# A change to a kernel

A Trainium2 kernel in raw Bass. Each change is traced through the code before it is run; then its result is given, and at the end why.

## The inputs

From the reference program:

~~~python
kernel_name = 'mk_rec_standalone_d1_rec_r8_b0fd76'
_drawn_inputs = setup_inputs
def setup_inputs(seed: int=0):
    np.random.seed(seed)
    _w = jnp.asarray
    def _rec_inputs():
        import jax
        import jax.numpy as jnp
        _rk = jax.random.key(seed)
        r_x = -0.000104943 + 0.999951 * jax.random.normal(jax.random.fold_in(_rk, 1), (512, 64, 768), jnp.float32)
        r_D = jax.random.randint(jax.random.fold_in(_rk, 2), (512,), 0, 4, jnp.int32)
        return (r_x, r_D)
    r_x, r_D = _rec_inputs()
    def _L0_rec_setup():
        import jax, jax.numpy as jnp
        import numpy as np
        B, L, DM, H, E, HD = (512, 64, 768, 4, 8, 384)
        EPS = 1e-05
        key = jax.random.key(seed)
        ks = jax.random.split(key, 10)
        s = lambda k, sh: jax.random.normal(k, sh, jnp.float32) * 0.02
        return dict(x=jax.random.normal(ks[0], (B, L, DM), jnp.float32), D=jax.random.randint(ks[1], (B,), 0, H), aw=s(ks[2], (DM,)), gW1=s(ks[3], (H, DM, HD)), gb1=jnp.zeros((H, HD), jnp.float32), gW2=s(ks[4], (H, HD, E)), gb2=jnp.zeros((H, E), jnp.float32), eW1=s(ks[5], (E, DM, DM)), eb1=jnp.zeros((E, DM), jnp.float32), bn1_g=jnp.ones((E, DM), jnp.float32), bn1_b=jnp.zeros((E, DM), jnp.float32), eW2=s(ks[6], (E, DM, HD)), eb2=jnp.zeros((E, HD), jnp.float32), bn2_g=jnp.ones((E, HD), jnp.float32), bn2_b=jnp.zeros((E, HD), jnp.float32), hW=s(ks[7], (H, HD, 2)), hb=jnp.zeros((H, 2), jnp.float32))
    _L0_rec_all = _L0_rec_setup()
    _L0_rec_in = {k: v for k, v in _L0_rec_all.items() if k in ('aw', 'gW1', 'gb1', 'gW2', 'gb2', 'eW1', 'eb1', 'bn1_g', 'bn1_b', 'eW2', 'eb2', 'bn2_g', 'bn2_b', 'hW', 'hb')}
    del _L0_rec_all
    return {'r_x': r_x, 'r_D': r_D, 'L0_rec_aw': _L0_rec_in['aw'], 'L0_rec_gW1': _L0_rec_in['gW1'], 'L0_rec_gb1': _L0_rec_in['gb1'], 'L0_rec_gW2': _L0_rec_in['gW2'], 'L0_rec_gb2': _L0_rec_in['gb2'], 'L0_rec_eW1': _L0_rec_in['eW1'], 'L0_rec_eb1': _L0_rec_in['eb1'], 'L0_rec_bn1_g': _L0_rec_in['bn1_g'], 'L0_rec_bn1_b': _L0_rec_in['bn1_b'], 'L0_rec_eW2': _L0_rec_in['eW2'], 'L0_rec_eb2': _L0_rec_in['eb2'], 'L0_rec_bn2_g': _L0_rec_in['bn2_g'], 'L0_rec_bn2_b': _L0_rec_in['bn2_b'], 'L0_rec_hW': _L0_rec_in['hW'], 'L0_rec_hb': _L0_rec_in['hb']}
def setup_inputs(seed=0):
    import zlib
    import numpy as np
    out = dict(_drawn_inputs(seed))
    spreads = {'L0_rec_gb1': (0.0, 0.8),
     'L0_rec_gb2': (0.0, 2.0),
     'L0_rec_eb1': (0.0, 0.8),
     'L0_rec_bn1_g': (1.0, 0.6),
     'L0_rec_bn1_b': (0.0, 0.8),
     'L0_rec_eb2': (0.0, 2.0),
     'L0_rec_bn2_g': (1.0, 0.6),
     'L0_rec_bn2_b': (0.0, 2.0),
     'L0_rec_hb': (0.0, 2.0)}
    factors = {'r_x': 8.0,
     'L0_rec_aw': 8.0,
     'L0_rec_gW1': 8.0,
     'L0_rec_gW2': 8.0,
     'L0_rec_eW1': 8.0,
     'L0_rec_eW2': 8.0,
     'L0_rec_hW': 2.767}
    for name, (base, spread) in spreads.items():
        noise = np.random.default_rng([zlib.crc32(name.encode()), seed]).standard_normal(out[name].shape)
        drawn = base * np.exp(spread * noise) if base else spread * noise
        out[name] = jnp.asarray(drawn.astype(out[name].dtype))
    for name, factor in factors.items():
        out[name] = (out[name] * factor).astype(out[name].dtype)
    return out
~~~

## The kernel

This version passes the check below. Parts that the changes do not touch are left out, as marked.

~~~python
from contextlib import ExitStack
import concourse.bass as bass
from concourse import mybir
F32 = mybir.dt.float32
F32R = mybir.dt.float32r
BF16 = mybir.dt.bfloat16
I32 = mybir.dt.int32
ALU = mybir.AluOpType
ACT = mybir.ActivationFunctionType
AX = mybir.AxisListType
P = 128
EPS = 1e-05
BN_SCALE = float((1.0 + EPS) ** -0.5)
CHUNK = 256
CG = 4
ROUND_TILES = 8
RING_ROUNDS = 4
BLOCK_ROUNDS = 8
RAW = 4
SPLIT = 3
AHEAD = 2
KU = 3
MT = 3
UNIT_COLS = MT * P
WIN = 30
LOW = 32
ZB = 4
IN_FLIGHT = 4
NATIVE = 3
THIRDS = 3
def rec_kernel(nc, x, D, aw, gW1, gb1, gW2, gb2, eW1, eb1, bn1_g, bn1_b, eW2, eb2, bn2_g, bn2_b, hW, hb, out):
    B, L, DM = x.shape
    H, _, HD = gW1.shape
    E = eW1.shape[0]
    KT = DM // P
    HT = HD // P
    NCH = B // CHUNK
    CB = CHUNK // P
    NBLK = B // P
    ROUNDS = NBLK * BLOCK_ROUNDS
# ... lines 41 to 45 left out
    with ExitStack() as ctx:
        def sb(name, shape, dt=F32):
            return ctx.enter_context(nc.sbuf_tensor(name, shape, dt))
        def psum(name, shape):
            return ctx.enter_context(nc.psum_tensor(name, shape, F32))
        def sem(name):
            return ctx.enter_context(nc.semaphore(name))
        PANELS = []
# ... lines 54 to 61 left out
        UNITS = [(c, kind, q, half) for c, kind, q in PANELS for half in range(2)]
        SLOTS = len(UNITS)
        PANEL_AT = {p: n for n, p in enumerate(PANELS)}
        def is_native(c, q):
            return c == 0 and q < NATIVE
        def panel_of(c, kind, q):
            return PANEL_AT[(c, kind, q)]
        def unit_of(c, kind, q, half):
            return 2 * PANEL_AT[(c, kind, q)] + half
        def is_split(u):
            c, kind, q, _ = UNITS[u]
            return kind != "c" or not is_native(c, q)
        SPLITS = []
        for u in range(SLOTS):
            SPLITS.append((SPLITS[-1] if SPLITS else 0) + is_split(u))
        SPLIT_UNITS = [u for u in range(SLOTS) if is_split(u)]
        def raw_slot(u):
            return (SPLITS[u] - 1) % RAW
        def split_slot(u):
            return (SPLITS[u] - 1) % SPLIT
        def tiles(panel, m):
            return MT * panel + m + 1
        SPLIT_EXPERTS = [(c, q) for c in range(NCH) for q in range(E) if not is_native(c, q)]
        SPLIT_EXPERT_AT = {e: n for n, e in enumerate(SPLIT_EXPERTS)}
        def h1_count(c, q, panel):
            return 2 * SPLIT_EXPERT_AT[(c, q)] + panel + 1
        def before_expert(c, q):
            if q:
                return c, q - 1
            return (c - 1, E - 1) if c else None
        def h1_slot(c, q, panel):
            at = unit_of(c, "ab"[panel], q, 1) + 2
            if panel == 0 and q and not is_native(c, q - 1):
                at = max(at, unit_of(c, "c", q - 1, 0) + 2)
            return min(at, unit_of(c, "c", q, panel) - 1)
# ... lines 97 to 100 left out
        ADD_SLOT = {unit_of(c, "c", q, 1) + 2: (c, q) for c in range(NCH) for q in range(E) if (c, q) != (NCH - 1, E - 1)}
        PICK_SLOT = {unit_of(c, "c", q, 0): (c, q) for c in range(NCH) for q in range(E)}
        def gate_at(c):
            return unit_of(c, "g", 0, 0)
        GATE_LOGITS, GATE_COPY, GATE_PICK, GATE_NORM, GATE_SET = (
            {gate_at(c) + n: c for c in range(NCH)} for n in (2 * H, 2 * H + 1, 2 * H + 2, 2 * H + 3, 2 * H + 4))
        HEAD_SLOT = gate_at(1) + 2 * H + 4
        FIRST_ROUNDS = CB * BLOCK_ROUNDS
        SLOT_THIRD = THIRDS * FIRST_ROUNDS + 1
        def to_score(third):
            return range(3 * third, min(3 * third + 3, ROUND_TILES))
        BLOCK_SLOT = {THIRDS * (BLOCK_ROUNDS * (b + 1) + 1) - SLOT_THIRD: b for b in range(CB, NBLK)}
# ... lines 113 to 134 left out
        with nc.sbuf_tensor("w2raw", [P, 2, KU, UNIT_COLS], F32) as w2raw:
# ... lines 136 to 142 left out
        gb2_bc = sb("gb2_bc", [P, H, E])
        hb_bc = sb("hb_bc", [P, H, 2])
# ... lines 145 to 165 left out
        gW2_rows, hW_rows = w2_flat[:, 0:P * E], w2_flat[:, P * E:P * (E + 2)]
        D_i, D_f = (w2_flat[0:NBLK, P * (E + n):P * (E + n + 1)] for n in (2, 3))
        hid_b = w2raw[:, :, :, :].rearrange("p a k n -> p (a k n)")[:, 0:KT * CHUNK].rearrange("p (t n) -> p t n", t=KT)
        prm = h1[:, 0, 0:2 * P].rearrange("p (a n) -> p a n", a=2)
        prm_rows = h2[:, 0, 0:2 * P].rearrange("p (a n) -> p a n", a=2)
        glogit = rows[:, 0:CHUNK]
        gsel = rows[:, CHUNK:CHUNK + CB * H * E].rearrange("p (b h e) -> p b h e", b=CB, h=H)
        feat_ps = psum("feat_ps", [P, 2, 512])
        z_ps = psum("z_ps", [P, ZB, 512])
# ... lines 175 to 180 left out
        prm_loaded = sem("prm_loaded")
# ... lines 182 to 187 left out
        zeroed = sem("zeroed")
# ... lines 189 to 192 left out
        params_ready = sem("params_ready")
        scored = sem("scored")
        summed = sem("summed")
        pen_ready = sem("pen_ready")
# ... lines 197 to 207 left out
        feat_turned = sem("feat_turned")
        feat_hi_ready = sem("feat_hi_ready")
        feat_ready = sem("feat_ready")
        hi_ready = sem("hi_ready")
        lo_ready = sem("lo_ready")
# ... lines 213 to 238 left out
        def x_count(r):
            return 16 * (r // RING_ROUNDS + 1)
        def wait_unit_used(eng, u):
            if u % 2 == 0:
                eng.wait_ge(half_used, u // 2 + 1)
            else:
                eng.wait_ge(z_ready, tiles(u // 2, MT - 1))
        def wait_loaded(eng, u):
            _, _, q, half = UNITS[u]
            if is_split(u):
                eng.wait_ge(w_loaded[raw_slot(u)], 16 * ((SPLITS[u] - 1) // RAW + 1))
            else:
                eng.wait_ge(w2_loaded[half], 16 * (q + 1))
        N1, N2 = E * KT, E * HT
        GW2_AT = 2 * P
        HW_AT = GW2_AT + H * HT * E
        D_AT = HW_AT + H * HT * 2
        PRM_LOADS = 12
        def hidden(head, m):
            return (h1, hid_b)[head // 2][:, HT * (head % 2) + m, :]
        def turned_feat(b, g):
            return (z_ps if b < CB else feat_ps)[:, g, 0:KU * P]
        block = ctx.enter_context(nc.Block())
        @block.sync
        def _(sp):
            def load_round(r):
                if r == FIRST_ROUNDS:
                    for u in range(AHEAD):
                        sp.wait_ge(w_loaded[u], 16)
                if r >= RING_ROUNDS:
                    sp.wait_ge(feat_added, r + 1 - RING_ROUNDS)
                for j in range(CG):
                    rr, jj = divmod(r * CG + j - IN_FLIGHT, CG)
                    if rr >= 0:
                        sp.wait_ge(x_loaded[rr % RING_ROUNDS][jj], x_count(rr))
                    b, rb = divmod(r, BLOCK_ROUNDS)
                    sp.dma_start(xring[:, r % RING_ROUNDS, j, :, :],
                                 x_v[b, rb, :, j, :, :]).then_inc(x_loaded[r % RING_ROUNDS][j], 16)
            for r in range(RING_ROUNDS):
                load_round(r)
            sp.wait_ge(zeroed, 1)
            for a, at, src in ((0, 0, eb1), (0, N1, bn1_g), (0, 2 * N1, eb2), (1, 0, bn1_b), (1, N1, bn2_g),
                               (1, N1 + N2, bn2_b), (1, N1 + 2 * N2, gb1)):
                src = src.rearrange("e (m p) -> (e m) p", p=P)
                sp.dma_start(prm_rows[at:at + src.shape[0], a, :], src).then_inc(prm_loaded, 16)
            sp.dma_start(D_i.bitcast(I32), D.rearrange("(b p) -> b p", p=P)).then_inc(prm_loaded, 16)
            sp.dma_start(gW2_rows, gW2.rearrange("h (m p) e -> (h m) (p e)", p=P)).then_inc(prm_loaded, 16)
            sp.dma_start(hW_rows, hW.rearrange("h (m p) c -> (h m) (p c)", p=P)).then_inc(prm_loaded, 16)
            sp.dma_start(gb2_bc[:, :, :], gb2.partition_broadcast(P)).then_inc(prm_loaded, 16)
            sp.dma_start(hb_bc[:, :, :], hb.partition_broadcast(P)).then_inc(prm_loaded, 16)
            for r in range(RING_ROUNDS, ROUNDS):
                load_round(r)
            sp.wait_ge(out_ready, NCH)
            sp.dma_start(out.rearrange("(b p) c -> p b c", p=P), out_sb[:, :, :]).then_inc(stored, 16)
            sp.wait_ge(stored, 16)
        @block.gpsimd
        def _(pool):
            nc.gpsimd.memset(ident[:, :], 0.0).then_inc(ident_zero, 1)
            pool.wait_ge(ident_zero, 1)
            nc.gpsimd.affine_select(out=ident[:, :], in_=ident[:, :], compare_op=ALU.not_equal, fill=1.0,
                                    base=0, pattern=[[-1, P]], channel_multiplier=1).then_inc(ident_ready, 1)
            for u in range(SLOTS):
                c, kind, q, half = UNITS[u]
                if u in (0, 2):
                    r = FIRST_ROUNDS - 1
                    pool.wait_ge(x_loaded[r % RING_ROUNDS][CG - 2 if u == 0 else CG - 1], x_count(r))
                ks = slice(KU * half, KU * half + KU)
                if kind == "g":
                    src = gW1_v[q, :, ks, :]
                elif kind == "c":
                    src = eW2_v[q, :, ks, :]
                else:
                    cols = UNIT_COLS * (kind == "b")
                    src = eW1_v[q, :, ks, cols:cols + UNIT_COLS]
                if is_split(u):
                    if SPLITS[u] > RAW:
                        pool.wait_ge(lo_ready, SPLITS[u] - RAW)
                    pool.dma_start(wraw[:, raw_slot(u), :, :], src).then_inc(w_loaded[raw_slot(u)], 16)
                else:
                    if q == 0:
                        pool.wait_ge(logits_ready, 1)
                    else:
                        wait_unit_used(pool, unit_of(c, "c", q - 1, half))
                    pool.dma_start(w2raw[:, half, :, :], src).then_inc(w2_loaded[half], 16)
        @block.scalar
        def _(act):
            act.dma_start(aw_bc[:, :], aw.partition_broadcast(P)).then_inc(aw_loaded, 16)
            def split_hi(u):
                if u >= SLOTS or not is_split(u):
                    return
                wait_loaded(act, u)
                if SPLITS[u] > SPLIT:
                    wait_unit_used(act, SPLIT_UNITS[SPLITS[u] - 1 - SPLIT])
                nc.scalar.activation(whi[:, split_slot(u), :, :], wraw[:, raw_slot(u), :, :],
                                     ACT.Copy).then_inc(hi_ready, 1)
            def sum_rows(r, ts):
                for t in ts:
                    j, i = divmod(t, 2)
                    if i == 0:
                        act.wait_ge(x_loaded[r % RING_ROUNDS][j], x_count(r))
                    at = r * ROUND_TILES + t
                    if at >= 2:
                        act.wait_ge(summed, at - 1)
                    if t == 0 and r >= 2:
                        act.wait_ge(mask_ready, r - 1)
                    nc.scalar.activation(copy_out[:, t % 2, :], xring[:, r % RING_ROUNDS, j, i, :], ACT.Copy,
                                         accum_out=rowsum[:, r % 2, t:t + 1]).then_inc(summed, 1)
            def softmax_exp(r):
                act.wait_ge(max_ready, r + 1)
                for h in range(2):
                    last = nc.scalar.activation(prob[0:ROUND_TILES, h, :], soft_ps[0:ROUND_TILES, L * h:L * h + L], ACT.Exp,
                                                bias=neg_max[:, r % 2, h:h + 1], accum_out=expsum[:, h:h + 1])
                last.then_inc(exp_ready, 1)
            def place_probs(r):
                act.wait_ge(prob_turned, r + 1)
                if r:
                    act.wait_ge(feat_added, r)
                for h in range(2):
                    p = slice(L * h, L * h + L)
                    last = nc.scalar.activation(pwin[p, :, WIN + h], soft_ps[p, P:P + ROUND_TILES], ACT.Copy)
                last.then_inc(pwin_ready, 1)
            def copy_rows(b):
                act.wait_ge(feat_added, (b + 1) * BLOCK_ROUNDS)
                nc.scalar.activation(rows[:, 0:DM // 2], feat_ps[:, 0, 0:DM // 2], ACT.Copy).then_inc(rows_a, 1)
            def features_hi(b, g):
                act.wait_ge(feat_turned, 2 * b + g + 1)
                c, j = divmod(b, CB)
                nc.scalar.activation(feat_hi[:, c, KU * g:KU * g + KU, P * j:P * j + P],
                                     turned_feat(b, g).rearrange("p (k n) -> p k n", k=KU),
                                     ACT.Copy).then_inc(feat_hi_ready, 1)
            def read_tile(panel, m, dest, col, scaled):
                act.wait_ge(z_ready, tiles(panel, m))
                src = z_ps[:, (MT * panel + m) % ZB, 0:CHUNK]
                if scaled:
                    ins = nc.scalar.activation(dest, src, ACT.Relu, bias=bias[:, col:col + 1], scale=scale[:, col:col + 1])
                else:
                    ins = nc.scalar.activation(dest, src, ACT.Relu, bias=bias[:, col:col + 1])
                ins.then_inc(z_read, 1)
            def read_h1(c, q, half, ms):
                panel = panel_of(c, "ab"[half], q)
                before = before_expert(c, q)
                if ms[0] == 0 and (q == 0 or before is not None):
                    if q == 0:
                        act.wait_ge(logits_ready, c + 1)
                    elif is_native(*before):
                        wait_unit_used(act, unit_of(before[0], "c", before[1], half))
                    else:
                        act.wait_ge(h1_ready, h1_count(*before, half))
                for m in ms:
                    t = MT * half + m
                    read_tile(panel, m, h1[:, t, :], KT * q + t, True)
            def read_h2(c, q, ms):
                if ms[0] == 0:
                    if q:
                        act.wait_ge(rep_added, E * c + q)
                    elif c:
                        act.wait_ge(rep_added, E * c)
                    else:
                        act.wait_ge(params_ready, 1)
                for m in ms:
                    read_tile(panel_of(c, "c", q), m, h2[:, m, :], N1 + HT * q + m, True)
            def read_gate(c, head, ms):
                if ms[0] == 0 and head % 2 == 0:
                    if not c:
                        act.wait_ge(params_ready, 1)
                    elif head == 0:
                        act.wait_ge(h1_ready, h1_count(c - 1, E - 1, 1))
                    else:
                        wait_unit_used(act, unit_of(c - 1, "c", E - 1, 1))
                for m in ms:
                    read_tile(panel_of(c, "g", head), m, hidden(head, m), N1 + N2 + HT * head + m, False)
            def read_panel(u, ms):
                c, kind, q, half = UNITS[u]
                if half == 0:
                    return
                if kind == "g":
                    read_gate(c, q, ms)
                elif kind == "c":
                    read_h2(c, q, ms)
                else:
                    read_h1(c, q, "ab".index(kind), ms)
            def gate_exp(c):
                act.wait_ge(gmax_ready, c + 1)
                for b in range(CB):
                    last = nc.scalar.activation(gexp[:, b, :], gl[:, b, :], ACT.Exp, bias=gmax[:, b:b + 1],
                                                accum_out=gsum[:, b:b + 1])
                last.then_inc(gexp_ready, 1)
            def head_exp(c):
                act.wait_ge(omax_ready, c + 1)
                for b in range(CB):
                    last = nc.scalar.activation(oexp[:, b, :], ol[:, b, :], ACT.Exp, bias=omax[:, b:b + 1],
                                                accum_out=osum[:, b:b + 1])
                last.then_inc(oexp_ready, 1)
            for r in range(FIRST_ROUNDS):
                sum_rows(r, range(0, 4))
                if r:
                    softmax_exp(r - 1)
                sum_rows(r, range(4, 5))
                if r == BLOCK_ROUNDS + 1:
                    copy_rows(0)
                sum_rows(r, range(5, 7))
                if r:
                    place_probs(r - 1)
                sum_rows(r, range(7, ROUND_TILES))
                if r == BLOCK_ROUNDS + 1:
                    for g in range(2):
                        features_hi(0, g)
            softmax_exp(FIRST_ROUNDS - 1)
            split_hi(0)
            place_probs(FIRST_ROUNDS - 1)
            split_hi(1)
            sum_rows(FIRST_ROUNDS, to_score(0))
            copy_rows(1)
            for g in range(2):
                features_hi(1, g)
            for s in range(SLOTS):
                r, third = divmod(SLOT_THIRD + s, THIRDS)
                if s - 1 in BLOCK_SLOT:
                    copy_rows(BLOCK_SLOT[s - 1])
                if r <= ROUNDS:
                    split_hi(s + AHEAD)
                if s:
                    read_panel(s - 1, (2,))
                if r > ROUNDS:
                    split_hi(s + AHEAD)
                if s - 2 in BLOCK_SLOT:
                    for g in range(2):
                        features_hi(BLOCK_SLOT[s - 2], g)
                if s in GATE_NORM:
                    gate_exp(GATE_NORM[s])
                ts = to_score(third) if r < ROUNDS else ()
                sum_rows(r, ts[:1])
                if third == 0 and FIRST_ROUNDS <= r - 2 < ROUNDS:
                    place_probs(r - 2)
                sum_rows(r, ts[1:2])
                if third == 1 and FIRST_ROUNDS < r <= ROUNDS:
                    softmax_exp(r - 1)
                sum_rows(r, ts[2:])
                read_panel(s, (0, 1))
                if s == HEAD_SLOT + 1:
# ... lines 479 to 482 left out
        def _(dve):
            links = [0]
            def link(ins):
                links[0] += 1
                ins.then_inc(link_dve, 1)
                dve.wait_ge(link_dve, links[0])
            nc.vector.memset(h2[:, :, :], 0.0).then_inc(zeroed, 1)
            nc.vector.memset(pwin[:, :, :], 0.0)
            nc.vector.memset(prob[:, :, :], 0.0)
# ... lines 492 to 496 left out
            def split_lo(u):
                if u >= SLOTS or not is_split(u):
                    return
                dve.wait_ge(hi_ready, SPLITS[u])
                nc.vector.tensor_tensor(wlo[:, split_slot(u), :, :], wraw[:, raw_slot(u), :, :],
                                        whi[:, split_slot(u), :, :].bitcast(F32), ALU.subtract).then_inc(lo_ready, 1)
            def score_tiles(r, ts):
                for t in ts:
                    j, i = divmod(t, 2)
                    if i == 0:
                        dve.wait_ge(x_loaded[r % RING_ROUNDS][j], x_count(r))
                    at = r * ROUND_TILES + t
                    if at >= 2:
                        dve.wait_ge(scored, at - 1)
                    nc.vector.tensor_tensor_reduce(
                        out=prod_out[:, t % 2, :], in0=xring[:, r % RING_ROUNDS, j, i, :], in1=aw_bc[:, :], scale=1.0,
                        scalar=0.0, op0=ALU.mult, op1=ALU.add, accum_out=score[:, r % 2, t:t + 1]).then_inc(scored, 1)
            def mask_scores(r):
                dve.wait_ge(summed, (r + 1) * ROUND_TILES)
                nc.vector.tensor_scalar(penalty[:, :], rowsum[:, r % 2, :], 0.0, -3e38, ALU.is_equal,
                                        ALU.mult).then_inc(pen_ready, 1)
                dve.wait_ge(pen_ready, r + 1)
                dve.wait_ge(scored, (r + 1) * ROUND_TILES)
                nc.vector.scalar_tensor_tensor(out=masked[:, r % 2, :], in0=penalty[:, :], scalar=3.0,
                                               in1=score[:, r % 2, :], op0=ALU.mult, op1=ALU.add).then_inc(mask_ready, 1)
            def softmax_max(r):
                dve.wait_ge(scores_turned, r + 1)
                nc.vector.tensor_reduce(neg_max[:, r % 2, :],
                                        soft_ps[0:ROUND_TILES, 0:P].rearrange("t (h l) -> t h l", h=2),
                                        AX.X, ALU.max, negate=True).then_inc(max_ready, 1)
            def softmax_norm(r):
                dve.wait_ge(exp_ready, r + 1)
                nc.vector.reciprocal(recip[:, :], expsum[:, :]).then_inc(recip_ready, 1)
                dve.wait_ge(recip_ready, r + 1)
                nc.vector.tensor_tensor(prob[0:ROUND_TILES, :, :], prob[0:ROUND_TILES, :, :],
                                        recip[:, :].unsqueeze(2).to_broadcast([ROUND_TILES, 2, L]),
                                        ALU.mult).then_inc(prob_ready, 1)
            def copy_rows(b):
                dve.wait_ge(feat_added, (b + 1) * BLOCK_ROUNDS)
                nc.vector.tensor_copy(rows[:, DM // 2:DM], feat_ps[:, 1, 0:DM // 2]).then_inc(rows_b, 1)
            def features_lo(b, g):
                dve.wait_ge(feat_hi_ready, 2 * b + g + 1)
                c, j = divmod(b, CB)
                ks = slice(KU * g, KU * g + KU)
                nc.vector.tensor_tensor(feat_lo[:, c, ks, P * j:P * j + P],
                                        turned_feat(b, g).rearrange("p (k n) -> p k n", k=KU),
                                        feat_hi[:, c, ks, P * j:P * j + P].bitcast(F32),
                                        ALU.subtract).then_inc(feat_ready, 1)
            def split_h1(c, q, half):
                n = SPLIT_EXPERT_AT[(c, q)]
# ... lines 547 to 561 left out
            def pick_gate(c, q):
                n = E * c + q
                if n:
                    dve.wait_ge(gate_bc_ready, n)
                nc.vector.tensor_copy(pick[:, :], sel[:, q:q + 1].to_broadcast([P, P])).then_inc(pick_ready, 1)
# ... lines 567 to 579 left out
            def add_last():
                c, q = NCH - 1, E - 1
                dve.wait_ge(gate_bc_ready, E * NCH)
                for m in range(HT):
                    dve.wait_ge(z_read, tiles(panel_of(c, "c", q), m))
                    nc.vector.tensor_tensor(h2[:, m, :], h2[:, m, :], gate_bc, ALU.mult).then_inc(last_gated, 1)
                    dve.wait_ge(last_gated, m + 1)
                    if m == 0:
                        dve.wait_ge(rep_added, E * NCH - 1)
                    nc.vector.tensor_tensor(rep[:, m, :], rep[:, m, :], h2[:, m, :], ALU.add).then_inc(last_added, 1)
            def head_pick(c):
                dve.wait_ge(out_logits, c + 1)
                for b in range(CB):
                    last = nc.vector.tensor_tensor(osel[:, b, :, :], out_ps[b].rearrange("p (h c) -> p h c", c=2),
                                                   hb_bc[:, :, :], ALU.add)
                link(last)
                link(nc.vector.tensor_tensor(osel[:, :, :, :], osel[:, :, :, :],
                                             head_is[:, CB * c:CB * c + CB, :].unsqueeze(3).to_broadcast([P, CB, H, 2]),
                                             ALU.mult))
                link(nc.vector.tensor_reduce(ol[:, :, :], osel[:, :, :, :].rearrange("p b h c -> p b c h"), AX.X, ALU.add))
                nc.vector.tensor_reduce(omax[:, :], ol[:, :, :], AX.X, ALU.max, negate=True).then_inc(omax_ready, 1)
            def head_norm(c):
                dve.wait_ge(oexp_ready, c + 1)
                link(nc.vector.reciprocal(orec[:, :], osum[:, :]))
                nc.vector.tensor_tensor(out_sb[:, CB * c:CB * c + CB, :], oexp[:, :, :],
                                        orec[:, :].unsqueeze(2).to_broadcast([P, CB, 2]),
                                        ALU.mult).then_inc(out_ready, 1)
            def gate_copy(c):
                dve.wait_ge(logits_ready, c + 1)
                for h in range(H):
                    rows_h = slice(32 * h, 32 * h + E)
                    last = nc.vector.tensor_copy(glogit[rows_h, :], logit_ps[rows_h, :])
                last.then_inc(gl_ready, 1)
            def gate_pick(c):
                dve.wait_ge(gl_turned, c + 1)
                for b in range(CB):
                    turned_b = turn_ps[:, P * b:P * b + P].rearrange("p (h e) -> p h e", h=H)
                    link(nc.vector.tensor_tensor(gsel[:, b, :, :], turned_b[:, :, 0:E], gb2_bc[:, :, :], ALU.add))
                    link(nc.vector.tensor_tensor(gsel[:, b, :, :], gsel[:, b, :, :],
                                                 head_is[:, CB * c + b, :].unsqueeze(2).to_broadcast([P, H, E]),
                                                 ALU.mult))
                    link(nc.vector.tensor_reduce(gl[:, b, :], gsel[:, b, :, :].rearrange("p h e -> p e h"),
                                                 AX.X, ALU.add))
                nc.vector.tensor_reduce(gmax[:, :], gl[:, :, :], AX.X, ALU.max, negate=True).then_inc(gmax_ready, 1)
            def gate_norm(c):
                dve.wait_ge(gexp_ready, c + 1)
                link(nc.vector.reciprocal(grec[:, :], gsum[:, :]))
                nc.vector.tensor_tensor(gate[:, :, :], gexp[:, :, :],
                                        grec[:, :].unsqueeze(2).to_broadcast([P, CB, E]),
                                        ALU.mult).then_inc(gate_ready, 1)
            def gate_set(c):
                dve.wait_ge(gate_turned, c + 1)
                if c:
                    dve.wait_ge(gate_bc_ready, E * c)
                nc.vector.tensor_copy(gateT[0:E, :], turn_ps[0:E, 0:CHUNK]).then_inc(gateT_hi_ready, 1)
                dve.wait_ge(gateT_hi_ready, c + 1)
                nc.vector.tensor_tensor(gateT[LOW:LOW + E, :], turn_ps[0:E, 0:CHUNK], gateT[0:E, :].bitcast(F32),
                                        ALU.subtract).then_inc(gateT_ready, 1)
            def set_params():
                dve.wait_ge(prm_turned, 1)
                nc.vector.tensor_copy(gW2_sb[:, :, :],
                                      turn_ps[:, GW2_AT:HW_AT].rearrange("p (e r) -> p r e", e=E))
                nc.vector.tensor_copy(hW_sb[:, :, :], turn_ps[:, HW_AT:D_AT].rearrange("p (c r) -> p r c", c=2))
                for h in range(H):
                    nc.vector.tensor_scalar(head_is[:, :, h], turn_ps[:, D_AT:D_AT + NBLK], float(h), None,
                                            ALU.is_equal)
                nc.vector.tensor_copy(prm[:, 0, 0:2 * N1 + N2], turn_ps[:, 0:2 * N1 + N2])
                nc.vector.tensor_copy(prm[:, 1, 0:N1 + 2 * N2 + H * HT],
                                      turn_ps[:, P:P + N1 + 2 * N2 + H * HT]).then_inc(prm_read, 1)
                dve.wait_ge(prm_read, 1)
                nc.vector.tensor_scalar(scale[:, 0:N1], prm[:, 0, N1:2 * N1], BN_SCALE, None, ALU.mult)
                link(nc.vector.tensor_scalar(scale[:, N1:N1 + N2], prm[:, 1, N1:N1 + N2], BN_SCALE, None, ALU.mult))
                nc.vector.tensor_tensor(bias[:, 0:N1], prm[:, 0, 0:N1], scale[:, 0:N1], ALU.mult)
                link(nc.vector.tensor_tensor(bias[:, N1:N1 + N2], prm[:, 0, 2 * N1:2 * N1 + N2], scale[:, N1:N1 + N2],
                                             ALU.mult))
                nc.vector.tensor_tensor(bias[:, 0:N1], bias[:, 0:N1], prm[:, 1, 0:N1], ALU.add)
                nc.vector.tensor_tensor(bias[:, N1:N1 + N2], bias[:, N1:N1 + N2],
                                        prm[:, 1, N1 + N2:N1 + 2 * N2], ALU.add)
                nc.vector.tensor_copy(bias[:, N1 + N2:N1 + N2 + H * HT],
                                      prm[:, 1, N1 + 2 * N2:N1 + 2 * N2 + H * HT]).then_inc(params_ready, 1)
            dve.wait_ge(aw_loaded, 16)
            for r in range(FIRST_ROUNDS):
                score_tiles(r, range(0, 1))
                if r:
                    mask_scores(r - 1)
                score_tiles(r, range(1, 3))
                if r:
                    softmax_max(r - 1)
                if r == BLOCK_ROUNDS + 2:
                    for g in range(2):
                        features_lo(0, g)
                score_tiles(r, range(3, 5))
                if r:
                    softmax_norm(r - 1)
                if r == BLOCK_ROUNDS + 1:
                    copy_rows(0)
                score_tiles(r, range(5, ROUND_TILES))
                if r == BLOCK_ROUNDS + 2:
                    dve.wait_ge(prm_loaded, 16 * PRM_LOADS)
                    nc.vector.tensor_copy(D_f, D_i.bitcast(I32)).then_inc(D_ready, 1)
            mask_scores(FIRST_ROUNDS - 1)
            set_params()
            softmax_max(FIRST_ROUNDS - 1)
            softmax_norm(FIRST_ROUNDS - 1)
            split_lo(0)
            split_lo(1)
            score_tiles(FIRST_ROUNDS, to_score(0))
            copy_rows(1)
            for g in range(2):
                features_lo(1, g)
            for s in range(SLOTS):
                r, third = divmod(SLOT_THIRD + s, THIRDS)
                if s in GATE_COPY:
                    gate_copy(GATE_COPY[s])
                if s in GATE_PICK:
                    gate_pick(GATE_PICK[s])
                if s - 1 in BLOCK_SLOT:
                    copy_rows(BLOCK_SLOT[s - 1])
                ts = to_score(third) if r < ROUNDS else ()
                score_tiles(r, ts[:1])
                if third == 0 and r <= ROUNDS:
                    mask_scores(r - 1)
                if third == 1 and FIRST_ROUNDS < r <= ROUNDS:
                    softmax_max(r - 1)
                if third == 2 and FIRST_ROUNDS < r <= ROUNDS:
                    softmax_norm(r - 1)
                split_lo(s + AHEAD)
                for c, q, half in H1_SLOT.get(s, ()):
                    split_h1(c, q, half)
                score_tiles(r, ts[1:])
                if s - 2 in BLOCK_SLOT:
                    for g in range(2):
# ... lines 712 to 729 left out
        def _(pe):
            def products(psum_tile, w_hi, w_lo, a_hi, a_lo, first, last):
                nc.tensor.matmul(psum_tile, w_hi, a_hi, start=first, stop=False)
                nc.tensor.matmul(psum_tile, w_hi, a_lo, start=False, stop=False)
                return nc.tensor.matmul(psum_tile, w_lo, a_hi, start=False, stop=last)
            def unit(u):
                c, kind, q, half = UNITS[u]
                panel = u // 2
                if is_split(u):
                    pe.wait_ge(lo_ready, SPLITS[u])
                    if kind == "c":
                        pe.wait_ge(h1_ready, h1_count(c, q, half))
                        a_hi, a_lo = h1_hi, h1_lo
                    else:
                        a_hi, a_lo = feat_hi[:, c, :, :], feat_lo[:, c, :, :]
                    slot = split_slot(u)
                else:
                    wait_loaded(pe, u)
                for m in range(MT):
                    z = z_ps[:, (MT * panel + m) % ZB, 0:CHUNK]
                    cols = slice(P * m, P * m + P)
                    if half == 0 and tiles(panel, m) > ZB:
                        pe.wait_ge(z_read, tiles(panel, m) - ZB)
                    for k in range(KU):
                        kk = KU * half + k
                        if is_split(u):
                            last = products(z, whi[:, slot, k, cols], wlo[:, slot, k, cols], a_hi[:, kk, :],
                                            a_lo[:, kk, :], kk == 0, kk == KT - 1)
                        else:
                            if m == 0:
                                pe.wait_ge(z_read, tiles(panel_of(c, "ab"[half], q), k))
                            last = nc.tensor.matmul(z, w2raw[:, half, k, cols], h1[:, kk, :], start=(kk == 0),
                                                    stop=(kk == KT - 1))
                    if half == 1:
                        last.then_inc(z_ready, 1)
                if half == 0:
                    last.then_inc(half_used, 1)
            def turn_scores(r):
                pe.wait_ge(mask_ready, r + 1)
                nc.tensor.transpose(soft_ps[0:ROUND_TILES, 0:P], masked[:, r % 2, :], ident[:, :]).then_inc(scores_turned, 1)
            def turn_probs(r):
                pe.wait_ge(prob_ready, r + 1)
                nc.tensor.transpose(soft_ps[:, P:2 * P], prob[:, :, :].rearrange("t h l -> t (h l)"),
                                    ident[:, :]).then_inc(prob_turned, 1)
            def add_features(r, between=None):
                pe.wait_ge(pwin_ready, r + 1)
                b, in_block = divmod(r, BLOCK_ROUNDS)
                if b and in_block == 0:
                    pe.wait_ge(rows_a, b)
                    pe.wait_ge(rows_b, b)
                    if b > CB:
                        pe.wait_ge(feat_ready, 2 * b)
                for i in range(2):
                    if i and between is not None:
                        turn_scores(between)
                    at = WIN - (4 * in_block + 2 * i)
                    for half in range(2):
                        for j in range(CG):
                            last = nc.tensor.matmul(feat_ps[32 * j:32 * j + 32, half, 0:DM // 2],
                                                    pwin[:, 2 * j + i, at:at + 32],
                                                    xring[:, r % RING_ROUNDS, j, i, DM // 2 * half:DM // 2 * (half + 1)],
                                                    start=(in_block == 0 and i == 0),
                                                    stop=(in_block == BLOCK_ROUNDS - 1 and i == 1),
                                                    tile_position=(0, 32 * j))
                last.then_inc(feat_added, 1)
            def turn_features(b):
                pe.wait_ge(rows_a, b + 1)
                pe.wait_ge(rows_b, b + 1)
                for g in range(2):
                    for k in range(KU):
                        last = nc.tensor.transpose(turned_feat(b, g)[:, P * k:P * k + P], rows[:, KU * g + k:DM:KT],
                                                   ident[:, :])
                    last.then_inc(feat_turned, 1)
            def gate_broadcast(c, q):
                n = E * c + q
                pe.wait_ge(pick_ready, n + 1)
                pe.wait_ge(gateT_ready, c + 1)
                if n:
                    pe.wait_ge(gated_ready, n)
                nc.tensor.matmul(gate_bc, pick[:, :], gateT[:, :], start=True, stop=True).then_inc(gate_bc_ready, 1)
            def gate_logits(c):
                pe.wait_ge(z_read, tiles(panel_of(c, "g", H - 1), MT - 1))
                if c:
                    pe.wait_ge(gated_ready, E * c)
                for m in range(HT):
                    for head in range(H):
                        last = nc.tensor.matmul(logit_ps[32 * head:32 * head + E, :], gW2_sb[:, HT * head + m, :],
                                                hidden(head, m), start=(m == 0), stop=(m == HT - 1),
                                                tile_position=(0, 32 * head))
                last.then_inc(logits_ready, 1)
            def head_logits(c):
                pe.wait_ge(feat_ready, 2 * NBLK)
                if c == 0:
                    pe.wait_ge(rep_added, E)
                for m in range(HT):
                    if c:
                        pe.wait_ge(last_added, m + 1)
                    for b in range(CB):
                        last = nc.tensor.matmul(out_ps[b], rep[:, m, P * b:P * b + P], hW_m[:, m, :, :],
                                                start=(m == 0), stop=(m == HT - 1))
                last.then_inc(out_logits, 1)
            def turn_gate_logits(c):
                pe.wait_ge(gl_ready, c + 1)
                for b in range(CB):
                    last = nc.tensor.transpose(turn_ps[:, P * b:P * b + P], glogit[:, P * b:P * b + P], ident[:, :])
                last.then_inc(gl_turned, 1)
            def turn_gate(c):
                pe.wait_ge(gate_ready, c + 1)
                for b in range(CB):
                    last = nc.tensor.transpose(turn_ps[0:E, P * b:P * b + P], gate[:, b, :], ident[:, :])
                last.then_inc(gate_turned, 1)
            def turn_params():
                pe.wait_ge(prm_loaded, 16 * PRM_LOADS)
                pe.wait_ge(D_ready, 1)
                for a, n in ((0, 2 * N1 + N2), (1, N1 + 2 * N2 + H * HT)):
                    nc.tensor.transpose(turn_ps[:, P * a:P * a + n], prm_rows[0:n, a, :], ident[0:n, 0:n])
                n = H * HT
                for src, cols, at in ((gW2_rows, E, GW2_AT), (hW_rows, 2, HW_AT)):
                    for e in range(cols):
                        nc.tensor.transpose(turn_ps[:, at + n * e:at + n * e + n], src[:, e::cols], ident[0:n, 0:n])
                last = nc.tensor.transpose(turn_ps[:, D_AT:D_AT + NBLK], D_f, ident[0:NBLK, 0:NBLK])
                last.then_inc(prm_turned, 1)
            pe.wait_ge(ident_ready, 1)
            turn_scores(0)
            for r in range(FIRST_ROUNDS):
                turn_probs(r)
                if r == BLOCK_ROUNDS:
                    turn_features(0)
                add_features(r, r + 1 if r + 1 < FIRST_ROUNDS else None)
                if r == BLOCK_ROUNDS + 2:
                    turn_params()
            turn_features(1)
            for s in range(SLOTS):
                r, third = divmod(SLOT_THIRD + s, THIRDS)
                if s in (gate_at(c) for c in range(NCH)):
                    pe.wait_ge(feat_ready, 2 * CB * (UNITS[s][0] + 1))
                unit(s)
                if s in GATE_LOGITS:
                    gate_logits(GATE_LOGITS[s])
                if s in GATE_COPY:
                    turn_gate_logits(GATE_COPY[s])
                if s in GATE_NORM:
                    turn_gate(GATE_NORM[s])
                if s == HEAD_SLOT:
                    head_logits(0)
                if s - 1 in PICK_SLOT:
                    gate_broadcast(*PICK_SLOT[s - 1])
                if third == 0 and FIRST_ROUNDS <= r - 2 < ROUNDS:
                    add_features(r - 2)
                if third == 0 and r <= ROUNDS:
                    turn_scores(r - 1)
                if third == 2 and FIRST_ROUNDS < r <= ROUNDS:
                    turn_probs(r - 1)
                if s - 1 in BLOCK_SLOT:
                    turn_features(BLOCK_SLOT[s - 1])
            head_logits(1)
_INS = ["r_x", "r_D"] + ["L0_rec_" + n for n in ("aw", "gW1", "gb1", "gW2", "gb2", "eW1", "eb1", "bn1_g", "bn1_b",
                                                 "eW2", "eb2", "bn2_g", "bn2_b", "hW", "hb")]
_OUTS = [((512, 2), "float32")]
def kernel(**inputs):
# ... lines 890 to 895 left out
    for name in _INS:
        a = _np.ascontiguousarray(inputs[name])
        arrays[f"in_{name}_dram"] = a
        args.append(nc.dram_tensor(f"in_{name}_dram", a.shape, _mybir.dt.from_np(a.dtype), kind="ExternalInput").ap())
    for i, (shape, dtype) in enumerate(_OUTS):
        dt = _mybir.dt.from_np(_np.dtype(dtype))
        args.append(nc.dram_tensor(f"out_{i}_dram", shape, dt, kind="ExternalOutput").ap())
    rec_kernel(nc, *args)
    r = _run(nc, [arrays], core_ids=[0])
    return r.results[0]["out_0_dram"]
~~~

## The check

Each version is built for the chip and then run in the instruction-level simulator with its race detector on. The run must end, and the outputs must be finite and agree with the reference within bounds. A version can fail by a data race, a semaphore race, a deadlock, NaN or inf, wrong values, a read of memory that it has not written, or a refusal by the build. The simulator fills memory that was never written with NaN and refuses most reads of bytes that still belong to an earlier tile.

## Change 1, to the kernel above

~~~diff
--- before.py
+++ after.py
@@ -274,19 +274,7 @@
                     b, rb = divmod(r, BLOCK_ROUNDS)
                     sp.dma_start(xring[:, r % RING_ROUNDS, j, :, :],
                                  x_v[b, rb, :, j, :, :]).then_inc(x_loaded[r % RING_ROUNDS][j], 16)
-            for r in range(RING_ROUNDS):
-                load_round(r)
-            sp.wait_ge(zeroed, 1)
-            for a, at, src in ((0, 0, eb1), (0, N1, bn1_g), (0, 2 * N1, eb2), (1, 0, bn1_b), (1, N1, bn2_g),
-                               (1, N1 + N2, bn2_b), (1, N1 + 2 * N2, gb1)):
-                src = src.rearrange("e (m p) -> (e m) p", p=P)
-                sp.dma_start(prm_rows[at:at + src.shape[0], a, :], src).then_inc(prm_loaded, 16)
-            sp.dma_start(D_i.bitcast(I32), D.rearrange("(b p) -> b p", p=P)).then_inc(prm_loaded, 16)
-            sp.dma_start(gW2_rows, gW2.rearrange("h (m p) e -> (h m) (p e)", p=P)).then_inc(prm_loaded, 16)
-            sp.dma_start(hW_rows, hW.rearrange("h (m p) c -> (h m) (p c)", p=P)).then_inc(prm_loaded, 16)
-            sp.dma_start(gb2_bc[:, :, :], gb2.partition_broadcast(P)).then_inc(prm_loaded, 16)
-            sp.dma_start(hb_bc[:, :, :], hb.partition_broadcast(P)).then_inc(prm_loaded, 16)
-            for r in range(RING_ROUNDS, ROUNDS):
+            for r in range(ROUNDS):
                 load_round(r)
             sp.wait_ge(out_ready, NCH)
             sp.dma_start(out.rearrange("(b p) c -> p b c", p=P), out_sb[:, :, :]).then_inc(stored, 16)
@@ -297,6 +285,17 @@
             pool.wait_ge(ident_zero, 1)
             nc.gpsimd.affine_select(out=ident[:, :], in_=ident[:, :], compare_op=ALU.not_equal, fill=1.0,
                                     base=0, pattern=[[-1, P]], channel_multiplier=1).then_inc(ident_ready, 1)
+            pool.wait_ge(zeroed, 1)
+            pool.wait_ge(scored, 2)
+            for a, at, src in ((0, 0, eb1), (0, N1, bn1_g), (0, 2 * N1, eb2), (1, 0, bn1_b), (1, N1, bn2_g),
+                               (1, N1 + N2, bn2_b), (1, N1 + 2 * N2, gb1)):
+                src = src.rearrange("e (m p) -> (e m) p", p=P)
+                pool.dma_start(prm_rows[at:at + src.shape[0], a, :], src).then_inc(prm_loaded, 16)
+            pool.dma_start(D_i.bitcast(I32), D.rearrange("(b p) -> b p", p=P)).then_inc(prm_loaded, 16)
+            pool.dma_start(gW2_rows, gW2.rearrange("h (m p) e -> (h m) (p e)", p=P)).then_inc(prm_loaded, 16)
+            pool.dma_start(hW_rows, hW.rearrange("h (m p) c -> (h m) (p c)", p=P)).then_inc(prm_loaded, 16)
+            pool.dma_start(gb2_bc[:, :, :], gb2.partition_broadcast(P)).then_inc(prm_loaded, 16)
+            pool.dma_start(hb_bc[:, :, :], hb.partition_broadcast(P)).then_inc(prm_loaded, 16)
             for u in range(SLOTS):
                 c, kind, q, half = UNITS[u]
                 if u in (0, 2):
@@ -447,10 +446,11 @@
             split_hi(0)
             place_probs(FIRST_ROUNDS - 1)
             split_hi(1)
-            sum_rows(FIRST_ROUNDS, to_score(0))
             copy_rows(1)
+            sum_rows(FIRST_ROUNDS, to_score(0)[:1])
             for g in range(2):
                 features_hi(1, g)
+            sum_rows(FIRST_ROUNDS, to_score(0)[1:])
             for s in range(SLOTS):
                 r, third = divmod(SLOT_THIRD + s, THIRDS)
                 if s - 1 in BLOCK_SLOT:
@@ -635,7 +635,7 @@
                 dve.wait_ge(gateT_hi_ready, c + 1)
                 nc.vector.tensor_tensor(gateT[LOW:LOW + E, :], turn_ps[0:E, 0:CHUNK], gateT[0:E, :].bitcast(F32),
                                         ALU.subtract).then_inc(gateT_ready, 1)
-            def set_params():
+            def copy_head_params():
                 dve.wait_ge(prm_turned, 1)
                 nc.vector.tensor_copy(gW2_sb[:, :, :],
                                       turn_ps[:, GW2_AT:HW_AT].rearrange("p (e r) -> p r e", e=E))
@@ -643,6 +643,7 @@
                 for h in range(H):
                     nc.vector.tensor_scalar(head_is[:, :, h], turn_ps[:, D_AT:D_AT + NBLK], float(h), None,
                                             ALU.is_equal)
+            def set_params():
                 nc.vector.tensor_copy(prm[:, 0, 0:2 * N1 + N2], turn_ps[:, 0:2 * N1 + N2])
                 nc.vector.tensor_copy(prm[:, 1, 0:N1 + 2 * N2 + H * HT],
                                       turn_ps[:, P:P + N1 + 2 * N2 + H * HT]).then_inc(prm_read, 1)
@@ -678,15 +679,17 @@
                     dve.wait_ge(prm_loaded, 16 * PRM_LOADS)
                     nc.vector.tensor_copy(D_f, D_i.bitcast(I32)).then_inc(D_ready, 1)
             mask_scores(FIRST_ROUNDS - 1)
+            softmax_max(FIRST_ROUNDS - 1)
+            copy_head_params()
+            softmax_norm(FIRST_ROUNDS - 1)
             set_params()
-            softmax_max(FIRST_ROUNDS - 1)
-            softmax_norm(FIRST_ROUNDS - 1)
             split_lo(0)
             split_lo(1)
-            score_tiles(FIRST_ROUNDS, to_score(0))
             copy_rows(1)
+            score_tiles(FIRST_ROUNDS, to_score(0)[:1])
             for g in range(2):
                 features_lo(1, g)
+            score_tiles(FIRST_ROUNDS, to_score(0)[1:])
             for s in range(SLOTS):
                 r, third = divmod(SLOT_THIRD + s, THIRDS)
                 if s in GATE_COPY:
@@ -771,7 +774,7 @@
                 pe.wait_ge(prob_ready, r + 1)
                 nc.tensor.transpose(soft_ps[:, P:2 * P], prob[:, :, :].rearrange("t h l -> t (h l)"),
                                     ident[:, :]).then_inc(prob_turned, 1)
-            def add_features(r, between=None):
+            def add_features(r, between=None, turn_at=(1, 0)):
                 pe.wait_ge(pwin_ready, r + 1)
                 b, in_block = divmod(r, BLOCK_ROUNDS)
                 if b and in_block == 0:
@@ -780,10 +783,10 @@
                     if b > CB:
                         pe.wait_ge(feat_ready, 2 * b)
                 for i in range(2):
-                    if i and between is not None:
-                        turn_scores(between)
                     at = WIN - (4 * in_block + 2 * i)
                     for half in range(2):
+                        if between is not None and (i, half) == turn_at:
+                            turn_scores(between)
                         for j in range(CG):
                             last = nc.tensor.matmul(feat_ps[32 * j:32 * j + 32, half, 0:DM // 2],
                                                     pwin[:, 2 * j + i, at:at + 32],
@@ -855,14 +858,15 @@
                 turn_probs(r)
                 if r == BLOCK_ROUNDS:
                     turn_features(0)
-                add_features(r, r + 1 if r + 1 < FIRST_ROUNDS else None)
+                add_features(r, r + 1 if r + 1 < FIRST_ROUNDS else None, (0, 1) if r + 2 == FIRST_ROUNDS else (1, 0))
                 if r == BLOCK_ROUNDS + 2:
                     turn_params()
             turn_features(1)
             for s in range(SLOTS):
                 r, third = divmod(SLOT_THIRD + s, THIRDS)
-                if s in (gate_at(c) for c in range(NCH)):
-                    pe.wait_ge(feat_ready, 2 * CB * (UNITS[s][0] + 1))
+                for c in range(NCH):
+                    if s - gate_at(c) in (0, 1):
+                        pe.wait_ge(feat_ready, 2 * CB * (c + 1) - 1 + s - gate_at(c))
                 unit(s)
                 if s in GATE_LOGITS:
                     gate_logits(GATE_LOGITS[s])
~~~

### Trace

1. The hunks, in order.
   - Sync: the 12 parameter loads and `sp.wait_ge(zeroed, 1)` leave, and `load_round` runs 0..ROUNDS-1 in one loop.
   - GpSimd: the same loads enter after `affine_select`, behind `zeroed >= 1` and a new `scored >= 2`. They touch `prm_rows`, `D_i`, `gW2_rows`, `hW_rows`, `gb2_bc`, `hb_bc` and `prm_loaded`.
   - Scalar: `copy_rows(1)` comes before round 16's sums; tile 0, then both `features_hi(1, g)`, then tiles 1 and 2.
   - Vector: `set_params` is split. The order is `softmax_max(15)`, `copy_head_params`, `softmax_norm(15)`, `set_params`. `score_tiles(16, ..)` is split as on Scalar.
   - Tensor: `turn_at` moves `turn_scores(15)` inside `add_features(14)`. The `feat_ready` wait before the gate units is split over two slots.

2. Sizes: CB = 2, NBLK = 4, FIRST_ROUNDS = 16, ROUNDS = 32, KT = 6, KU = 3, ZB = 4, MT = 3.

3. Can the moved loads hang? GpSimd waits `scored >= 2`, which comes from `score_tiles(0, 0:1)` and tile 1 in `range(1, 3)`. These need `aw_loaded` (Scalar queue) and `x_loaded` (Sync queue), and neither depends on GpSimd. `mask_scores` first runs at r = 1. Vector's own `prm_loaded >= 192` wait comes at r = 10. Sync at r = 16 needs `w_loaded[0]` and `[1]`, issued by GpSimd after the 12 loads and after round 15's x data. No cycle appears.

4. Are the loads legal and ordered from that queue? Source and destination dtypes match (`D_i.bitcast(I32)` with int32 `D`), so there is no cast, and the Trainium skill says plain DMAs may be issued from GpSimd. Seven table loads, plus `D`, two row loads and two broadcasts make 12, equal to PRM_LOADS. Every printed wait on `prm_loaded` asks for the full 192, so completion order among them does not matter. `prm_rows` lies in `h2`, whose memset increments `zeroed`, and that wait moved along with the loads. The later w2raw loads wait for `logits_ready`, long after the parameter transposes.

5. Does Sync lose a guard with the block? `load_round(4)` still waits `feat_added >= 1`, and the IN_FLIGHT waits are computed from r alone. For r = 0, j = 0, divmod(-4, 4) gives rr = -1, so it is skipped. Nothing is lost.

6. Scalar's order: `copy_rows(1)` waits `feat_added >= 16`, which needs `pwin_ready` 16 from `place_probs(15)`, already issued earlier. `sum_rows(16, [0])` waits `x_loaded[0][0] >= 80`, `summed >= 127` and `mask_ready >= 15`, all reached independently. Tile 1 is j = 0, i = 1, covered by tile 0's x wait; tile 2 waits for its own group. `features_hi(1, 0)` and `(1, 1)` need `feat_turned` 3 and 4, which follow both halves of `copy_rows(1)`. That closes it.

7. Vector's order: `softmax_max(15)` needs `scores_turned` 16, and PE issues that transpose in `add_features(14)` after `mask_ready` 16. `mask_scores(15)` precedes it on Vector. `copy_head_params` waits `prm_turned`, so the later `set_params` on the same queue is covered for `turn_ps`. `params_ready` still follows every bias write, and `read_gate(0, 0, ..)` waits for it before writing `h1`, where `prm` lives. `softmax_norm(15)` touches only `prob`, `recip` and `expsum`.

8. `turn_scores(15)` at (0, 1) in round 14: it needs the round 15 sums. Scalar issues `place_probs(14)` before tile 7, and PE has passed `pwin_ready >= 15`, so the remaining sum does not wait for round 14's features. `soft_ps` is a different tensor from `feat_ps`, and round 14 has in_block = 6, so no start flag falls there. No loop arises.

9. The split wait. Old: before unit gate_at(0), `feat_ready >= 2*2*1 = 4`. New: at slot gate_at(0), 4 - 1 + 0 = 3; at the next slot, 4. `features_lo` increments once per (b, g), so 3 means (0,0), (0,1) and (1,0) are done, while (1,1) may still be pending. As operands this suffices for half 0: unit 0 uses kk = 0..2, the g = 0 part of `feat_hi`/`feat_lo`. Half 1 uses kk = 3..5 after the value 4.

10. Does anything besides the operands depend on the old value? `turned_feat(b, g)` is `(z_ps if b < CB else feat_ps)[:, g, 0:KU * P]`. For b = 1 it is `z_ps`: (1,0) in bank index 0 and (1,1) in bank index 1, columns 0..383. Both `features_hi(1, 1)` on Scalar and `features_lo(1, 1)` on Vector read bank index 1.

11. What does the first gate unit write? The PANELS lines are left out. Every kind but "c" reads features and "c" reads h1 produced from them, and the only feature wait on PE in the slot loop is at gate_at(c), so the gate of chunk 0 is taken as panel 0. There `z = z_ps[:, (MT * panel + m) % ZB, 0:CHUNK]` gives banks 0, 1, 2 for m = 0, 1, 2. At m = 1, three k steps of three products write bank 1, columns 0..255, and the first carries start. These are the bytes the (1,1) transposes left for Scalar and Vector.

12. Is that write held by something else? `tiles(0, 1) = 2` is not above ZB, so there is no `z_read` wait. `lo_ready >= 1` comes from `split_lo(0)`, which Vector issues before `features_lo`. The nine matmuls of m = 0 signal nothing and wait for nothing on Vector. `feat_ready` 3 fires at the end of `features_lo(1, 0)`; `features_lo(1, 1)` is issued next and has no edge back to PE until the wait for 4 at slot 1, after all of unit 0. Thus the m = 1 write and the Vector read of bank 1 are unordered. `features_hi(1, 1)` is likewise unordered, since `features_lo(1, 0)` needs only `feat_hi_ready` 3. PE may take longer over m = 0 than Vector over its read, but that is timing, not order. The skill's PSUM page says a TensorE write against another engine's access in the same bank and quadrant is a collision.

13. Chunk 1: at gate_at(1) the wait is 7, then 8. Blocks 2 and 3 turn through `feat_ps`, which the units do not write, so the split does no harm there.

14. Weighing: the moved loads, the reorderings and the transposes close on their semaphores. The weakened wait leaves PE's m = 1 tile of the first gate unit writing `z_ps` bank 1 while the reads of turned block 1, group 1 are unordered with it. If timing let the write come first, values would also be wrong, but the missing order exists on every schedule. The forecast is a data race on `z_ps`.

Verdict before the run: it fails with a data race (chance of passing: 7 in 100).

### Result

The version failed with a data race.

~~~text
PsumBankConflict: PSUM bank conflict (core 0): PE WRITE(z_ps) and the earlier Activation READ(z_ps) both use PSUM bank 3, partitions 0-31, and nothing orders them: the earlier instruction is Activation instruction #202 and engine PE is only synchronized with Activation instructions through #201.
Prior Instruction I-1045 : ACT Activation wait:S[feat_turned]>=4 out=[dt.float32r@feat_hi_set+896:[[3072, 128], [256, 3], [1, 128]]] in=[dt.float32@z_ps_set+512:[[2048, 128], [1, 384]], 0, 1, 0] func=ActivationFunctionType.Copy  update:S[feat_hi_ready]++1
Current Instruction I-4201 :  PE Matmult out=[dt.float32@z_ps_set+512:[[2048, 128], [1, 256]]] in=[dt.float32r@feat_hi_set:[[3072, 128], [1, 256]], dt.float32r@whi_set+128:[[3456, 128], [1, 128]]] start_tensor_calc=True stop_tensor_calc=False tile_size=(128, 128) tile_position=(0, 0) 
~~~

## Trying a fix

Step 12 found this fault. `I-4201` is unit 0's m = 1 start matmul into `z_ps` column 512, bank 3 of the message. `I-1045` is `features_hi(1, 1)`, Activation #202; `feat_ready >= 3` orders PE only after #201. The value 4 is owed before m = 1.

~~~diff
--- before.py
+++ after.py
@@ -752,4 +752,6 @@
                     z = z_ps[:, (MT * panel + m) % ZB, 0:CHUNK]
                     cols = slice(P * m, P * m + P)
+                    if u == gate_at(0) and m == 1:
+                        pe.wait_ge(feat_ready, 2 * CB)
                     if half == 0 and tiles(panel, m) > ZB:
                         pe.wait_ge(z_read, tiles(panel, m) - ZB)
~~~

Value 4 follows both readers of bank index 1: `features_lo(1, 1)` signals it after waiting for `feat_hi_ready >= 4`. Bank index 0, written at m = 0, is covered by 3, and chunk 1 turns through `feat_ps`. Neither reader needs a result of unit 0, so no cycle appears. What remains is a later fault hidden by the first stop, for instance through a left-out PSUM layout; that risk is modest. Chance of passing: 87 in 100.

The patched version passed the check.

The run confirms that, with the value 4 waited for before m = 1, nothing further is reported; it was not run on a chip. It cures the fault, since PE is held until both readers of bank index 1 are done. It gives up the overlap of the m = 1 and m = 2 tiles of unit 0 with group 1's split and keeps that of m = 0. Asking 4 before unit 0 would also do. Chunk 1's split wait was not tested alone.

## Why change 1 failed

The rule that decides is bank ownership: two engines may not touch one PSUM bank and quadrant without an order between them. The message applies it, and the Trainium skill's PSUM page states it: overlapping access raises an error and corrupts reads. Before the change, asking the full count ahead of the first gate unit protected these lines. A chip is exposed when the two accesses overlap in time. It is exposed too when the write simply lands first, because the matmul writes columns 0 to 255 of the 384 that the readers take (not run).

The trace in hindsight. The forecast was right. Step 12 decided it, with step 10 giving the bank of the reads and step 11 that of the write. One premise of step 11 is false: the wait at `gate_at(c)` is not the only feature wait in PE's slot loop, since `add_features` waits on `feat_ready` for b > CB and `head_logits` waits for 2 * NBLK. Neither comes before unit 0, so its conclusion stands. Step 11 also took the gate of chunk 0 as panel 0 although the PANELS lines are left out; the message agrees, with a matmul that reads `feat_hi_set` and writes `z_ps_set+512`. Step 12 put the Vector read first and Scalar's second; the message names Scalar's. The patched version keeps the moved loads, the reorderings and `turn_at`, so what steps 3 to 8 concluded about them holds in the simulator.

To carry over. When a wait is lowered because the operands of the next instructions are ready earlier, check also what that wait released: any memory those instructions write that other engines may still be reading or writing. In PSUM this covers the whole bank and quadrant, not only the bytes written.
